# A change to a kernel

A Trainium2 kernel in raw Bass. Each change is traced through the code before it is run; then its result is given, and at the end why.

## The inputs

From the reference program:

~~~python
kernel_name = 'mk_decoder_preln_d2_seqx_r8_e7a213'
~~~

The reference program's inputs, by name, type and shape:

~~~text
x: float32 [2, 512, 128]
ctx_1024: float32 [2, 77, 128]
mask_BxSxS2_bk1: bool [2, 512, 77]
mask_Bx1x1xS2_if1: int32 [2, 1, 1, 77]
L0_attn_W_in: float32 [384, 128]
L0_attn_W_out: float32 [128, 128]
L0_attn_W_g1: float32 [128, 128]
L0_attn_W_g2: float32 [128, 128]
L0_attn_ln_w: float32 [128]
L0_xattn_Wq: float32 [128, 128]
L0_xattn_bq: float32 [128]
L0_xattn_Wk: float32 [128, 128]
L0_xattn_bk: float32 [128]
L0_xattn_Wv: float32 [128, 128]
L0_xattn_bv: float32 [128]
L0_xattn_Wo: float32 [128, 128]
L0_xattn_bo: float32 [128]
L0_ffn_Wr: float32 [128, 8]
L0_ffn_br: float32 [8]
L0_ffn_W1: float32 [8, 128, 256]
L0_ffn_W3: float32 [8, 128, 256]
L0_ffn_W2: float32 [8, 256, 128]
L1_attn_Wq: float32 [128, 128]
L1_attn_bq: float32 [128]
L1_attn_Wk: float32 [128, 128]
L1_attn_bk: float32 [128]
L1_attn_Wv: float32 [128, 128]
L1_attn_bv: float32 [128]
L1_xattn_Wq: float32 [128, 128]
L1_xattn_bq: float32 [128]
L1_xattn_Wk: float32 [128, 128]
L1_xattn_bk: float32 [128]
L1_xattn_Wv: float32 [128, 128]
L1_xattn_bv: float32 [128]
L1_xattn_Wo: float32 [128, 128]
L1_xattn_bo: float32 [128]
L1_ffn_Wr: float32 [128, 8]
L1_ffn_W1: float32 [8, 128, 512]
L1_ffn_b1: float32 [8, 512]
L1_ffn_W2: float32 [8, 512, 128]
L1_ffn_b2: float32 [8, 128]
~~~

## The kernel

This version passes the check below. Parts that the changes do not touch are left out, as marked.

~~~python
from collections import namedtuple
from contextlib import ExitStack
import numpy as np
import concourse.bass as bass
from concourse import mybir
ALU = mybir.AluOpType
ACT = mybir.ActivationFunctionType
AX = mybir.AxisListType
F32 = mybir.dt.float32
BF16 = mybir.dt.bfloat16
U32 = mybir.dt.uint32
I32 = mybir.dt.int32
U8 = mybir.dt.uint8
B, S, D = 2, 512, 128
P = 128
TPB = S // P
NT = B * TPB
KEYS, H, HD = 77, 16, 8
HK = H * KEYS
NCH = -(-HK // P)
LASTR = HK - (NCH - 1) * P
NHC = 3
E0, I0 = 8, 256
C0 = I0 // P
E1, I1 = 8, 512
C1 = I1 // P
CAP = int(S / E1 * 1.25)
LEVELS = 8
EPS = 1e-5
BIG = 1024.0
HEADS_OF_BANK = (6, 6, 4)
HEAD_BASE = (0, 6, 12)
HLO = [min(P * c // KEYS, H - NHC) for c in range(NCH)]
XSCALE = float(HD) ** -0.5
ASCALE = float(D) ** -0.5
LN_X, LN_GLA, LN_X0, LN_F0, LN_ATT, LN_X1, LN_F1 = range(7)
LN_AT = {kb: n for n, kb in enumerate([
    (LN_X, 0), (LN_X, 1), (LN_GLA, 0), (LN_GLA, 1), (LN_X0, 0), (LN_X0, 1), (LN_F0, 0), (LN_F0, 1),
    (LN_ATT, 0), (LN_X1, 0), (LN_ATT, 1), (LN_X1, 1), (LN_F1, 0), (LN_F1, 1)])}
LN_BEFORE = [[LN_AT[LN_X0, 1] + 1 + (i > 6) for i in range(NT + 2)],
             [LN_AT[LN_ATT, 1] + 1 + (i > 3) + (i > 6) for i in range(NT + 2)]]
UNITS = [(b, e) for b in range(B) for e in range(E0)]
LEVEL_BANK = ((5, 6), (7, 4))
VREP_BANK = (3, 1)
A_TILES = ((0,), (1, 3), (2,))
A_COLS = (S, S, 2 * P)
A_PLACE = {0: (0, 0), 1: (1, 0), 3: (1, 3 * P), 2: (2, 0)}
def columns(*parts):
    at, out = 0, {}
    for name, n in parts:
        out[name] = (at, n)
        at += n
    return out, at
EARLY, EARLY_N = columns(("win", 3 * D), ("wg1", D), ("wg2", D), ("wout", D), ("lnw", 1), ("ident", P))
GLA_MASK_N = LEVELS * P
WORK, WORK_N = columns(
# ... lines 57 to 64 left out
HALF, HALF_N = columns(("ident", P), ("below", P), ("ones", P), ("future", P), ("maskout", HK))
def program(nc, x, early, glamask, work, half, padmask, keymask, keyrows, ffn0, ffn1, out):
    ctx = ExitStack()
    with ctx:
        def sb(name, shape, dt=F32):
            return ctx.enter_context(nc.sbuf_tensor(name, shape, dt))
        X = sb("X", [P, NT, D])
        N = sb("N", [P, NT, D])
        nT = sb("nT", [P, NT * P])
# ... lines 74 to 82 left out
        def wk(name, lo=0, n=None):
            at, size = WORK[name]
            return work_sb[:, at + lo:at + (size if n is None else lo + n)]
        def ea(name, lo=0, n=None):
            at, size = EARLY[name]
            return early_sb[:, at + lo:at + (size if n is None else lo + n)]
        def hf(name, rows=P):
            at, size = HALF[name]
            return half_sb[0:rows, at:at + size].bitcast(BF16)
# ... lines 92 to 118 left out
        heads = sb("heads", [P, H, HD])
        headsT = sb("headsT", [P, P])
# ... lines 121 to 124 left out
        two = sb("two", [P, 3, NT])
        sel = sb("sel", [P, 2, NT, E0])
        coef = sb("coef", [P, NT, E0])
# ... lines 128 to 145 left out
        bank = [ctx.enter_context(nc.psum_tensor(f"bank{i}", [P, 512], F32)) for i in range(8)]
# ... lines 147 to 159 left out
        s = namedtuple("Signals", names)(*[ctx.enter_context(nc.semaphore(n)) for n in names])
# ... lines 161 to 163 left out
        ident = ea("ident")
        def total(level, b):
            if level == 0:
                return seq(decay, b)
            at = sum(NT * P >> i for i in range(1, level))
            n = S >> level
            return totals[:, at + b * n:at + (b + 1) * n]
# ... lines 171 to 216 left out
            def add_bias(l, b):
                pool.wait_ge(s.normed, LN_AT[LN_X1 if l else LN_X0, b] + 1)
                xs = X[:, b * TPB:(b + 1) * TPB, :]
                bo = wk("bo1" if l else "bo0").rearrange("p (one d) -> p one d", one=1).broadcast_to([P, TPB, D])
                pool.tensor_tensor(xs, xs, bo, ALU.add).then_inc(s.x_bias, 1)
            def attention(b):
                pool.wait_ge(s.a_max, b + 1)
                pool.partition_all_reduce(gmax[:, b:b + 1], amax[:, b, 3:4], P, bass.bass_isa.ReduceOp.max).then_inc(s.a_gmax, 1)
                pool.wait_ge(s.a_sum, b + 1)
                pool.partition_all_reduce(gsum[:, b:b + 1], asum[:, b, 3:4], P, bass.bass_isa.ReduceOp.add).then_inc(s.a_gsum, 1)
# ... lines 227 to 241 left out
        def _(act):
            def ln_rstd(k, b):
                i = LN_AT[k, b]
                act.wait_ge(s.moments, i + 1)
                if i:
                    act.wait_ge(s.normed, i)
                act.activation(logvar[:, :], moments[:, :, 1], ACT.Ln, bias=tiny[:, 0:1]).then_inc(s.logvar, 1)
                act.wait_ge(s.logvar, i + 1)
                act.activation(rstd[:, :], logvar[:, :], ACT.Exp, scale=-0.5).then_inc(s.rstd, 1)
            def ln_out(k, b, scale=1.0):
                act.wait_ge(s.turned, LN_AT[k, b] + 1)
                act.activation(seq(nT, b), bank[7][:, :], ACT.Copy, scale=scale).then_inc(s.nT, 1)
            act.wait_ge(s.setup, 1)
            act.preload_act_table_set("natural_log_exp_and_others")
# ... lines 256 to 279 left out
            for b in range(B):
                ln_rstd(LN_GLA, b)
                ln_out(LN_GLA, b, scale=ea("lnw"))
            def query(l, b):
                act.wait_ge(s.q_mm, 2 * l + b + 1)
                act.activation(seq(qT, b), bank[5][:, :], ACT.Identity, bias=wk(f"bq{l}")).then_inc(s.qT_ready, 1)
            def attention(b, part):
                if part == 0:
                    act.wait_ge(s.a_qk, 2 * b + 1)
                    act.activation(seq(aqT, b), bank[5][:, :], ACT.Identity, bias=wk("abq")).then_inc(s.a_q, 1)
                elif part == 1:
                    act.wait_ge(s.a_qk, 2 * b + 2)
                    act.activation(seq(akT, b), bank[5][:, :], ACT.Identity, bias=wk("abk")).then_inc(s.a_k, 1)
                elif part < 5:
                    k = part - 2
                    act.wait_ge(s.a_score, 3 * b + k + 1)
                    act.copy(expo[:, b, k, 0:A_COLS[k]], bank[5][:, 0:A_COLS[k]]).then_inc(s.a_raw, 1)
                else:
                    act.wait_ge(s.a_gmax, b + 1)
                    act.mul(nmax[:, b:b + 1], gmax[:, b:b + 1], -ASCALE).then_inc(s.a_nmax, 1)
                    act.wait_ge(s.a_nmax, b + 1)
                    for k, n in enumerate(A_COLS):
                        act.activation(expo[:, b, k, 0:n], expo[:, b, k, 0:n], ACT.Exp, bias=nmax[:, b:b + 1],
                                       scale=ASCALE, accum_out=asum[:, b, k:k + 1]).then_inc(s.a_exp, 1)
            def router_exp(b):
                cf = coef[:, b * TPB:(b + 1) * TPB, :]
                act.wait_ge(s.b_shift, b + 1)
                act.activation(cf, cf, ACT.Exp).then_inc(s.b_exp, 1)
            def cross(l):
                for i in range(NT + 2):
                    if i >= 2:
                        g = l * NT + i - 2
                        act.wait_ge(s.hT, g + 1)
                        act.activation(headsT[:, :], bank[7][:, 0:P], ACT.Identity, bias=wk(f"bv{l}")).then_inc(s.hT_ready, 1)
                    if 1 <= i <= NT:
                        g = l * NT + i - 1
                        if g:
                            act.wait_ge(s.pv, g)
                        for k in range(3):
                            act.wait_ge(s.pT, 3 * g + k + 1)
                            pt = bank[3 + (3 * g + k) % 2]
                            if k < 2:
                                act.copy(ptT[:, 4 * k:4 * k + 4, :].rearrange("p c q -> p (c q)"), pt[:, :]).then_inc(s.pT_ready, 1)
                            else:
                                act.copy(ptT[:, 8, :], pt[:, 0:P])
                                act.copy(ptT[0:LASTR, 9, :], pt[0:LASTR, P:2 * P]).then_inc(s.pT_ready, 1)
                    if i < NT:
                        g = l * NT + i
                        act.wait_ge(s.probs_ready, 3 * g + 3)
                        act.activation(probs[:, g % 2, :], probs[:, g % 2, :], ACT.Exp, scale=XSCALE).then_inc(s.exp_ready, 1)
                    if l == 0:
                        if i == 1:
                            ln_rstd(LN_X0, 1)
                            ln_out(LN_X0, 1)
                            query(0, 1)
                        if i == 6:
                            ln_rstd(LN_F0, 0)
                            ln_out(LN_F0, 0)
                    else:
                        if i == 0:
                            attention(1, 0)
                            attention(1, 1)
                        if i == 1:
                            for part in range(2, 5):
                                attention(1, part)
                        if i == 2:
                            attention(1, 5)
                        if i == 3:
                            ln_rstd(LN_X1, 1)
                            ln_out(LN_X1, 1)
                            query(1, 1)
                        if i == 6:
                            ln_rstd(LN_F1, 0)
                            ln_out(LN_F1, 0)
                        if i == 8:
                            router_exp(0)
            ln_rstd(LN_X0, 0)
            ln_out(LN_X0, 0)
            query(0, 0)
            cross(0)
            act.wait_ge(s.diff, 1)
            act.activation(two[:, 1, 0:TPB], two[:, 0, 0:TPB], ACT.Exp).then_inc(s.ediff, 1)
            ln_rstd(LN_F0, 1)
            ln_out(LN_F0, 1)
            act.wait_ge(s.diff, 2)
            act.activation(two[:, 1, TPB:NT], two[:, 0, TPB:NT], ACT.Exp).then_inc(s.ediff, 1)
            for i in range(len(UNITS)):
                for u in range(C0 * i, C0 * i + C0):
                    act.wait_ge(s.gu, u + 1)
                    if u >= 2:
                        act.wait_ge(s.hid, u - 1)
                    act.activation(gact[:, u % 2, :], bank[2 * (u % 2)][:, :], ACT.Silu).then_inc(s.act, 1)
                if i == E0 + 1:
                    act.preload_act_table_set("natural_log_exp_and_others")
                    ln_rstd(LN_ATT, 0)
                    ln_out(LN_ATT, 0)
                if i == E0 + 2:
                    attention(0, 0)
                    attention(0, 1)
                if i == E0 + 3:
                    for part in range(2, 5):
                        attention(0, part)
                if i == E0 + 4:
                    attention(0, 5)
                if i == E0 + 6:
                    act.preload_act_table_set("natural_log_exp_and_others")
                    ln_rstd(LN_X1, 0)
                    ln_out(LN_X1, 0)
                if i == E0 + 7:
                    query(1, 0)
            act.preload_act_table_set("natural_log_exp_and_others")
            ln_rstd(LN_ATT, 1)
            ln_out(LN_ATT, 1)
            cross(1)
            ln_rstd(LN_F1, 1)
            ln_out(LN_F1, 1)
            def dispatched(b):
                for hf_ in range(2):
                    act.wait_ge(s.xd, 2 * b + hf_ + 1)
                    act.copy(xd[:, 4 * hf_:4 * hf_ + 4, b, :],
                             bank[hf_][:, 0:4 * CAP].rearrange("p (e c) -> p e c", e=4)).then_inc(s.xd_ready, 1)
            def weights_turned(b):
                for e in range(E1):
                    act.wait_ge(s.dpT, b * E1 + e + 1)
                    act.copy(dpT[:, b, e, :], bank[2 + e % 2][0:CAP, :]).then_inc(s.dpT_ready, 1)
# ... lines 405 to 410 left out
        def _(dve):
            def ln_moments(k, b, src):
                i = LN_AT[k, b]
                if i:
                    dve.wait_ge(s.normed, i)
                for j in range(TPB):
                    last = dve.bn_stats(stats[:, j, :], src[:, b * TPB + j, :])
                last.then_inc(s.stats, 1)
                dve.wait_ge(s.stats, i + 1)
                for j in range(TPB):
                    last = dve.bn_aggr(moments[:, j, :], stats[:, j, :])
                last.then_inc(s.moments, 1)
            def ln_norm(k, b, src):
                i = LN_AT[k, b]
                dve.wait_ge(s.rstd, i + 1)
                if i:
                    dve.wait_ge(s.turned, i)
                for j in range(TPB):
                    last = dve.tensor_scalar(N[:, b * TPB + j, :], src[:, b * TPB + j, :], moments[:, j, 0:1],
                                             rstd[:, j:j + 1], ALU.subtract, ALU.mult)
                last.then_inc(s.normed, 1)
            def ln(k, b, src):
                ln_moments(k, b, src)
                ln_norm(k, b, src)
# ... lines 435 to 524 left out
            def router(k, b):
                n = B * k + b
                tb = slice(b * TPB, (b + 1) * TPB)
                dve.wait_ge(s.r_mm, n + 1)
                lg = bank[5][:, 0:TPB * E0].rearrange("p (j e) -> p j e", j=TPB)
                if k == 0:
                    dve.tensor_tensor(logits[:, tb, :], lg, wk("br0").rearrange("p (one e) -> p one e", one=1).broadcast_to([P, TPB, E0]),
                                      ALU.add).then_inc(s.logit, 1)
                else:
                    dve.tensor_copy(logits[:, tb, :], lg).then_inc(s.logit, 1)
                dve.wait_ge(s.logit, n + 1)
                for j in range(TPB):
                    last = dve.max(top[:, b * TPB + j, :], logits[:, b * TPB + j, :])
                last.then_inc(s.top, 1)
                dve.wait_ge(s.top, n + 1)
                if k == 0:
                    dve.tensor_tensor(two[:, 0, tb], top[:, tb, 1], top[:, tb, 0], ALU.subtract).then_inc(s.diff, 1)
                else:
                    dve.tensor_tensor(coef[:, tb, :], logits[:, tb, :], top[:, tb, 0:1].broadcast_to([P, TPB, E1]),
                                      ALU.subtract).then_inc(s.b_shift, 1)
                for j in range(TPB):
                    last = dve.max_index(topi[:, b * TPB + j, :], top[:, b * TPB + j, :], logits[:, b * TPB + j, :])
                last.then_inc(s.topi, 1)
                dve.wait_ge(s.topi, n + 1)
                dve.tensor_copy(topf[:, tb, :], topi[:, tb, 0:2]).then_inc(s.topf, 1)
                dve.wait_ge(s.topf, n + 1)
                ex = wk("experts").rearrange("p (one e) -> p one e", one=1).broadcast_to([P, TPB, E0])
                for r in range(2):
                    last = dve.tensor_tensor(sel[:, r, tb, :], ex, topf[:, tb, r:r + 1].broadcast_to([P, TPB, E0]), ALU.is_equal)
                last.then_inc(s.eq1, 1)
                dve.wait_ge(s.eq1, n + 1)
            def softmax_two(b):
                tb = slice(b * TPB, (b + 1) * TPB)
                dve.wait_ge(s.ediff, b + 1)
                dve.tensor_scalar(two[:, 2, tb], two[:, 1, tb], 1.0, None, ALU.add).then_inc(s.one, 1)
                dve.wait_ge(s.one, b + 1)
                dve.reciprocal(two[:, 0, tb], two[:, 2, tb]).then_inc(s.w1, 1)
                dve.wait_ge(s.w1, b + 1)
                dve.tensor_tensor(two[:, 2, tb], two[:, 0, tb], two[:, 1, tb], ALU.mult).then_inc(s.w2, 1)
                dve.wait_ge(s.w2, b + 1)
                for r, w in ((0, 0), (1, 2)):
                    last = dve.tensor_tensor(sel[:, r, tb, :], sel[:, r, tb, :],
                                             two[:, w, tb].rearrange("p (j one) -> p j one", one=1).broadcast_to([P, TPB, E0]), ALU.mult)
                last.then_inc(s.coef_p, 1)
                dve.wait_ge(s.coef_p, b + 1)
                dve.tensor_tensor(coef[:, tb, :], sel[:, 0, tb, :], sel[:, 1, tb, :], ALU.add).then_inc(s.coef, 1)
            def chosen(b):
                tb = slice(b * TPB, (b + 1) * TPB)
                dve.tensor_tensor(selh[:, tb, :], sel[:, 0, tb, :], sel[:, 1, tb, :], ALU.add).then_inc(s.selh, 1)
# ... lines 574 to 594 left out
            def attention(b, part):
                if part == 0:
                    dve.wait_ge(s.a_v, b + 1)
                    dve.tensor_tensor(av_sb[:, b * TPB:(b + 1) * TPB, :], bank[5][:, :].rearrange("p (j d) -> p j d", j=TPB),
                                      wk("abv").rearrange("p (one d) -> p one d", one=1).broadcast_to([P, TPB, D]),
                                      ALU.add).then_inc(s.av_ready, 1)
                elif part == 1:
                    for k, n in enumerate(A_COLS):
                        dve.wait_ge(s.a_raw, 3 * b + k + 1)
                        dve.tensor_reduce(amax[:, b, k:k + 1], expo[:, b, k, 0:n], AX.X, ALU.max).then_inc(s.a_pmax, 1)
                    dve.wait_ge(s.a_pmax, 3 * b + 3)
                    dve.tensor_reduce(amax[:, b, 3:4], amax[:, b, 0:3], AX.X, ALU.max).then_inc(s.a_max, 1)
                elif part == 2:
                    dve.wait_ge(s.a_exp, 3 * b + 3)
                    dve.tensor_reduce(asum[:, b, 3:4], asum[:, b, 0:3], AX.X, ALU.add).then_inc(s.a_sum, 1)
                else:
                    dve.wait_ge(s.a_gsum, b + 1)
                    dve.reciprocal(rtot[:, b:b + 1], gsum[:, b:b + 1]).then_inc(s.a_rtot, 1)
                    dve.wait_ge(s.a_rtot, b + 1)
                    dve.wait_ge(s.a_pv, b + 1)
                    xs = X[:, b * TPB:(b + 1) * TPB, :].rearrange("p j d -> p (j d)")
                    dve.scalar_tensor_tensor(out=xs, in0=bank[5][:, :], scalar=rtot[:, b:b + 1], in1=xs,
                                             op0=ALU.mult, op1=ALU.add).then_inc(s.x_att, 1)
            def cross(l):
                for i in range(NT + 2):
                    if i < NT:
# ... lines 621 to 623 left out
                        for k, (n, h0) in enumerate(zip(HEADS_OF_BANK, HEAD_BASE)):
                            dve.wait_ge(s.score, 3 * g + k + 1)
                            sc = bank[k][:, 0:n * KEYS].rearrange("p (h k) -> p h k", h=n)
                            dve.tensor_reduce(rowmax[:, h0:h0 + n], sc, AX.X, ALU.max).then_inc(s.rmax, 1)
                            dve.wait_ge(s.rmax, 3 * g + k + 1)
                            dve.tensor_tensor(
# ... lines 630 to 632 left out
                    if 1 <= i <= NT:
                        g = l * NT + i - 1
                        dve.wait_ge(s.pv, g + 1)
                        pvv = bank[6][:, 0:H * (HD + 1)].rearrange("p (h f) -> p h f", h=H)
                        if g:
                            dve.wait_ge(s.heads_r, g)
                        dve.reciprocal(rsum[:, :], pvv[:, :, HD]).then_inc(s.rsum_r, 1)
                        dve.wait_ge(s.rsum_r, g + 1)
                        if g:
                            dve.wait_ge(s.hT, g)
                        dve.tensor_tensor(heads[:, :, :], pvv[:, :, 0:HD],
                                          rsum[:, :].rearrange("p (h one) -> p h one", one=1).broadcast_to([P, H, HD]),
                                          ALU.mult).then_inc(s.heads_r, 1)
                    if i >= 2:
                        g = l * NT + i - 2
                        dve.wait_ge(s.wo, g + 1)
                        dve.wait_ge(s.x_bias, B * l + (i - 2) // TPB + 1)
                        dve.tensor_tensor(X[:, i - 2, :], X[:, i - 2, :], bank[7][:, P:2 * P], ALU.add).then_inc(s.x_res, 1)
                    if l == 0:
                        if i == 0:
# ... lines 653 to 656 left out
                        if i == 5:
                            dve.wait_ge(s.x_res, TPB)
                            ln_moments(LN_F0, 0, X)
                        if i == 6:
                            ln_norm(LN_F0, 0, X)
                        if i == 7:
                            router(0, 0)
                    else:
                        if i == 0:
                            attention(1, 0)
                        if i == 1:
                            attention(1, 1)
                        if i == 2:
                            attention(1, 2)
                            attention(1, 3)
                            dve.wait_ge(s.x_att, B)
                            ln_moments(LN_X1, 1, X)
                        if i == 3:
                            ln_norm(LN_X1, 1, X)
                        if i == 5:
                            dve.wait_ge(s.x_res, NT + TPB)
                            ln_moments(LN_F1, 0, X)
                        if i == 6:
                            ln_norm(LN_F1, 0, X)
                        if i == 7:
                            router(1, 0)
                            chosen(0)
            cross(0)
            softmax_two(0)
            dve.wait_ge(s.x_res, NT)
            ln(LN_F0, 1, X)
            router(0, 1)
            softmax_two(1)
            dve.wait_ge(s.coef, B)
            for i in range(len(UNITS) + 1):
                if i < len(UNITS):
                    for c in range(C0):
# ... lines 694 to 705 left out
                        last = dve.scalar_tensor_tensor(out=X[:, t, :], in0=bank[4][:, j * P:(j + 1) * P],
                                                        scalar=coef[:, t, e:e + 1], in1=X[:, t, :], op0=ALU.mult, op1=ALU.add)
                    last.then_inc(s.x_ffn, 1)
                if i == E0:
                    dve.wait_ge(s.x_ffn, E0)
                    ln_moments(LN_ATT, 0, X)
                if i == E0 + 1:
                    ln_norm(LN_ATT, 0, X)
                if i == E0 + 2:
                    attention(0, 0)
                if i == E0 + 3:
                    attention(0, 1)
                if i == E0 + 4:
                    attention(0, 2)
                if i == E0 + 5:
                    attention(0, 3)
                    dve.wait_ge(s.x_att, 1)
                    ln_moments(LN_X1, 0, X)
                if i == E0 + 6:
                    ln_norm(LN_X1, 0, X)
            dve.wait_ge(s.x_ffn, len(UNITS))
            ln(LN_ATT, 1, X)
            cross(1)
            dve.wait_ge(s.x_res, 2 * NT)
            ln_moments(LN_F1, 1, X)
            softmax_all(0)
# ... lines 732 to 735 left out
            for e in range(E1 + 1):
# ... lines 737 to 746 left out
                if e >= 1:
                    for b in range(B):
# ... lines 749 to 752 left out
                        dve.tensor_tensor(y1[:, (e - 1) % 2, b, :], bank[4 + b][0:CAP, 0:D],
                                          wk("b2", (e - 1) * D, D)[0:CAP, :], ALU.add).then_inc(s.y_ready, 1)
            for b in range(B):
                dve.wait_ge(s.comb, E1 + b)
# ... lines 757 to 759 left out
        def _(pe):
            def mm(o, l, r, start=True, stop=True, **kw):
                return pe.matmul(o, lhsT=l, rhs=r, start=start, stop=stop, **kw)
            def ln(k, b, residuals=0):
                i = LN_AT[k, b]
                pe.wait_ge(s.normed, i + 1)
                if i:
                    pe.wait_ge(s.nT, i)
                if residuals:
                    pe.wait_ge(s.x_res, residuals)
                for j in range(TPB):
                    last = pe.transpose(bank[7][:, j * P:(j + 1) * P], N[:, b * TPB + j, :], ident)
                last.then_inc(s.turned, 1)
            def turned(k, b):
                pe.wait_ge(s.nT, LN_AT[k, b] + 1)
            pe.wait_ge(s.early_in, 16)
            ln(LN_X, 0)
            for b in range(B):
                turned(LN_X, b)
                if b:
                    pe.wait_ge(s.k_ready, b)
                mm(bank[1][:, :], ea("win", 2 * D, D), seq(nT, b)).then_inc(s.p_lg, 1)
                if b:
                    pe.wait_ge(s.q_ready, b)
                mm(bank[0][:, :], ea("win", D, D), seq(nT, b)).then_inc(s.p_q, 1)
                if b:
                    pe.wait_ge(s.g1_ready, b)
# ... lines 787 to 857 left out
            for b in range(B):
# ... lines 859 to 862 left out
                last.then_inc(s.p_out, 1)
            def query(l, b):
                turned(LN_X1 if l else LN_X0, b)
                mm(bank[5][:, :], wk(f"wq{l}"), seq(nT, b)).then_inc(s.q_mm, 1)
            def router(l, b):
                turned(LN_F1 if l else LN_F0, b)
                for j in range(TPB):
                    last = mm(bank[5][:, j * E0:(j + 1) * E0], tile(nT, b * TPB + j), wk(f"wr{l}"))
                last.then_inc(s.r_mm, 1)
            def attention(b, part):
                if part == 0:
                    turned(LN_ATT, b)
                    mm(bank[5][:, :], wk("aq"), seq(nT, b)).then_inc(s.a_qk, 1)
                elif part == 1:
                    pe.wait_ge(s.a_q, b + 1)
                    mm(bank[5][:, :], wk("ak"), seq(nT, b)).then_inc(s.a_qk, 1)
                elif part == 2:
                    pe.wait_ge(s.a_k, b + 1)
                    for j in range(TPB):
                        last = mm(bank[5][:, j * P:(j + 1) * P], tile(nT, b * TPB + j), wk("av"))
                    last.then_inc(s.a_v, 1)
                elif part < 6:
                    k = part - 3
                    if k == 0:
                        pe.wait_ge(s.av_ready, b + 1)
                    else:
                        pe.wait_ge(s.a_raw, 3 * b + k)
                    for kt in A_TILES[k]:
                        at, n, q0 = A_PLACE[kt][1], S - kt * P, b * S + kt * P
                        o = bank[5][:, at:at + n]
                        mm(o[:, 0:P], tile(akT, b * TPB + kt), aqT[:, q0:q0 + P], stop=False)
                        last = mm(o[:, 0:P], hf("ident"), hf("future"), start=False)
                        if n > P:
                            last = mm(o[:, P:n], tile(akT, b * TPB + kt), aqT[:, q0 + P:q0 + n])
                    last.then_inc(s.a_score, 1)
                else:
                    pe.wait_ge(s.a_exp, 3 * b + 3)
                    for j in range(TPB):
                        for kt in range(j + 1):
                            k, at = A_PLACE[kt]
                            c = at + (j - kt) * P
                            last = mm(bank[5][:, j * P:(j + 1) * P], expo[:, b, k, c:c + P], av_sb[:, b * TPB + kt, :],
                                      start=(kt == 0), stop=(kt == j))
                    last.then_inc(s.a_pv, 1)
            def cross(l):
                for i in range(NT + 2):
# ... lines 909 to 918 left out
                            mm(o, tile(qT, i), kblk[:, l, b, cols], stop=False)
                            mT = tile(maskT0, i) if l == 0 else maskT1[:, b, :]
                            mm(o, mT, hf("maskout", KEYS)[:, cols], start=False).then_inc(s.score, 1)
                    if i >= 2:
                        g = l * NT + i - 2
                        pe.wait_ge(s.heads_r, g + 1)
                        if g:
                            pe.wait_ge(s.x_res, g)
                        pe.wait_ge(s.nT, LN_BEFORE[l][i])
                        pe.transpose(bank[7][:, 0:P], heads[:, :, :].rearrange("p h f -> p (h f)"), ident).then_inc(s.hT, 1)
                    if 1 <= i <= NT:
                        g, b = l * NT + i - 1, (i - 1) // TPB
                        pe.wait_ge(s.exp_ready, g + 1)
                        for k in range(3):
                            n = 3 * g + k
                            if n >= 2:
                                pe.wait_ge(s.pT_ready, n - 1)
                            for c in range(4 * k, min(4 * k + 4, NCH)):
                                rows = P if c < NCH - 1 else LASTR
                                last = pe.transpose(bank[3 + n % 2][0:rows, (c % 4) * P:(c % 4 + 1) * P],
                                                    probs[:, g % 2, c * P:c * P + rows], ident)
                            last.then_inc(s.pT, 1)
                        if g:
                            pe.wait_ge(s.heads_r, g)
                        for c in range(NCH):
                            if c % 4 == 0:
# ... lines 945 to 947 left out
                            last = mm(bank[6][:, lo:lo + NHC * (HD + 1)], ptT[0:rows, c, :],
                                      vblk[0:rows, l, b, c * NHC:(c + 1) * NHC, :].rearrange("p h f -> p (h f)"),
                                      start=(c == 0), stop=(c == NCH - 1), skip_group_check=True)
                        last.then_inc(s.pv, 1)
                    if i >= 2:
                        g = l * NT + i - 2
                        pe.wait_ge(s.hT_ready, g + 1)
                        mm(bank[7][:, P:2 * P], headsT[:, :], wk(f"wo{l}")).then_inc(s.wo, 1)
                    done = l * NT + max(i - 1, 0)
                    if l == 0:
                        if i == 1:
                            ln(LN_X0, 1, done)
                            query(0, 1)
                        if i == 6:
                            ln(LN_F0, 0, done)
                            router(0, 0)
                    else:
                        if i == 0:
                            for part in range(3):
                                attention(1, part)
                        if i == 1:
                            for part in range(3, 6):
                                attention(1, part)
                        if i == 2:
                            attention(1, 6)
                        if i == 3:
                            ln(LN_X1, 1, done)
                            query(1, 1)
                        if i == 6:
                            ln(LN_F1, 0, done)
                            router(1, 0)
                        if i == 8:
                            positions(0)
            def positions(b):
                pe.wait_ge(s.selh, b + 1)
                for j in range(TPB):
                    for i in range(j + 1):
                        last = mm(bank[5][:, j * E1:(j + 1) * E1], hf("below") if i == j else hf("ones"), selh[:, b * TPB + i, :],
                                  start=(i == 0), stop=(i == j))
                last.then_inc(s.pos, 1)
# ... lines 988 to 996 left out
            for i in range(len(UNITS) + 1):
# ... lines 998 to 1003 left out
                        for m in range(2):
                            last = mm(bank[2 * (u % 2) + m][:, :], ffn0_sb[:, e, m, c * P:(c + 1) * P], seq(nT, b))
                        last.then_inc(s.gu, 1)
                if i == 0:
                    ln(LN_F0, 1, NT)
                    pe.wait_ge(s.logit, 1)
                    router(0, 1)
                if i >= 1:
                    b, e = UNITS[i - 1]
                    pe.wait_ge(s.hid, C0 * i)
                    if i >= 2:
                        pe.wait_ge(s.x_ffn, i - 1)
                    for j in range(TPB):
                        for c in range(C0):
                            last = mm(bank[4][:, j * P:(j + 1) * P], hid[:, (i - 1) % 2, c, j * P:(j + 1) * P],
                                      ffn0_sb[:, e, 2, c * P:(c + 1) * P], start=(c == 0), stop=(c == C0 - 1))
                    last.then_inc(s.down, 1)
                if i == E0 + 1:
                    ln(LN_ATT, 0)
                    pe.wait_ge(s.logit, 2)
                if i == E0 + 2:
                    for part in range(3):
                        attention(0, part)
                if i == E0 + 3:
                    for part in range(3, 6):
                        attention(0, part)
                if i == E0 + 4:
                    attention(0, 6)
                if i == E0 + 6:
                    ln(LN_X1, 0)
                if i == E0 + 7:
                    query(1, 0)
            ln(LN_ATT, 1)
            cross(1)
            ln(LN_F1, 1, 2 * NT)
            def dispatch(b):
                pe.wait_ge(s.disp, (b + 1) * TPB)
                for half_ in range(2):
                    if b:
                        pe.wait_ge(s.xd_ready, half_ + 1)
                    for j in range(TPB):
                        t = b * TPB + j
                        last = mm(bank[half_][:, 0:4 * CAP], N[:, t, :],
                                  disp[:, t, 4 * half_:4 * half_ + 4, :].rearrange("p e c -> p (e c)"), start=(j == 0), stop=(j == TPB - 1))
                    last.then_inc(s.xd, 1)
            def turn_weights(b):
                pe.wait_ge(s.wdisp, (b + 1) * TPB)
                for e in range(E1):
                    n = b * E1 + e
                    if n >= 2:
                        pe.wait_ge(s.dpT_ready, n - 1)
                    for j in range(TPB):
                        last = pe.transpose(bank[2 + e % 2][0:CAP, j * P:(j + 1) * P], wdisp[:, b * TPB + j, e, :], ident)
                    last.then_inc(s.dpT, 1)
            pe.wait_ge(s.slot, 1)
            router(1, 1)
            dispatch(0)
            pe.wait_ge(s.logit, 4)
            positions(1)
            turn_weights(0)
# ... lines 1064 to 1096 left out
def constants():
# ... lines 1098 to 1102 left out
        key, query = r[:, None] // seg, r[None, :] // seg
# ... lines 1104 to 1111 left out
    def put(name, a):
        at, n = HALF[name]
        half[:a.shape[0], at:at + n] = a
# ... lines 1115 to 1118 left out
    put("maskout", np.tile(-1e18 * np.eye(KEYS), (1, H)))
    return levels.reshape(P, -1), head, rows.reshape(P, -1), both, (half.view(np.uint32) >> 16).astype(np.uint16)
def kernel(**a):
# ... lines 1122 to 1127 left out
    def pack(index, total, values):
        out = np.zeros((P, total), np.float32)
        for name, (at, n) in index.items():
            out[:, at:at + n] = values[name]
        return out
# ... lines 1133 to 1135 left out
    ctxT = [np.tile(a["ctx_1024"][b].T, (1, 3)) for b in range(B)]
# ... lines 1137 to 1160 left out
    args = [nc.dram_tensor(f"in_{n}", v.shape, mybir.dt.from_np(v.dtype), kind="ExternalInput").ap() for n, v in arrays.items()]
    out = nc.dram_tensor("out", (B, S, D), F32, kind="ExternalOutput").ap()
# ... lines 1163 to 1166 left out
~~~

## The check

Each version is built for the chip and then run in the instruction-level simulator with its race detector on. The run must end, and the outputs must be finite and agree with the reference within bounds. A version can fail by a data race, a semaphore race, a deadlock, NaN or inf, wrong values, a read of memory that it has not written, or a refusal by the build. The simulator fills memory that was never written with NaN and refuses most reads of bytes that still belong to an earlier tile.

## Change 1, to the kernel above

~~~diff
--- before.py
+++ after.py
@@ -307,15 +307,30 @@
                 act.activation(cf, cf, ACT.Exp).then_inc(s.b_exp, 1)
             def cross(l):
                 for i in range(NT + 2):
-                    if i >= 2:
-                        g = l * NT + i - 2
-                        act.wait_ge(s.hT, g + 1)
-                        act.activation(headsT[:, :], bank[7][:, 0:P], ACT.Identity, bias=wk(f"bv{l}")).then_inc(s.hT_ready, 1)
-                    if 1 <= i <= NT:
-                        g = l * NT + i - 1
-                        if g:
-                            act.wait_ge(s.pv, g)
-                        for k in range(3):
+                    if l == 0:
+                        if i == 2:
+                            ln_out(LN_X0, 1)
+                        if i == 3:
+                            query(0, 1)
+                        if i == 7:
+                            ln_out(LN_F0, 0)
+                    else:
+                        if i == 1:
+                            attention(1, 2)
+                        if i == 2:
+                            attention(1, 4)
+                            attention(1, 5)
+                        if i == 7:
+                            ln_out(LN_F1, 0)
+                    for k in range(3):
+                        if k == 2 and i >= 2:
+                            g = l * NT + i - 2
+                            act.wait_ge(s.hT, g + 1)
+                            act.activation(headsT[:, :], bank[7][:, 0:P], ACT.Identity, bias=wk(f"bv{l}")).then_inc(s.hT_ready, 1)
+                        if 1 <= i <= NT:
+                            g = l * NT + i - 1
+                            if g and k == 0:
+                                act.wait_ge(s.pv, g)
                             act.wait_ge(s.pT, 3 * g + k + 1)
                             pt = bank[3 + (3 * g + k) % 2]
                             if k < 2:
@@ -328,29 +343,23 @@
                         act.wait_ge(s.probs_ready, 3 * g + 3)
                         act.activation(probs[:, g % 2, :], probs[:, g % 2, :], ACT.Exp, scale=XSCALE).then_inc(s.exp_ready, 1)
                     if l == 0:
-                        if i == 1:
+                        if i == 0:
                             ln_rstd(LN_X0, 1)
-                            ln_out(LN_X0, 1)
-                            query(0, 1)
-                        if i == 6:
+                        if i == 5:
                             ln_rstd(LN_F0, 0)
-                            ln_out(LN_F0, 0)
-                    else:
+                    if l == 1:
+                        if i == 5:
+                            ln_rstd(LN_F1, 0)
                         if i == 0:
+                            ln_out(LN_ATT, 1)
                             attention(1, 0)
                             attention(1, 1)
                         if i == 1:
-                            for part in range(2, 5):
-                                attention(1, part)
-                        if i == 2:
-                            attention(1, 5)
+                            attention(1, 3)
                         if i == 3:
                             ln_rstd(LN_X1, 1)
                             ln_out(LN_X1, 1)
                             query(1, 1)
-                        if i == 6:
-                            ln_rstd(LN_F1, 0)
-                            ln_out(LN_F1, 0)
                         if i == 8:
                             router_exp(0)
             ln_rstd(LN_X0, 0)
@@ -360,36 +369,45 @@
             act.wait_ge(s.diff, 1)
             act.activation(two[:, 1, 0:TPB], two[:, 0, 0:TPB], ACT.Exp).then_inc(s.ediff, 1)
             ln_rstd(LN_F0, 1)
-            ln_out(LN_F0, 1)
-            act.wait_ge(s.diff, 2)
-            act.activation(two[:, 1, TPB:NT], two[:, 0, TPB:NT], ACT.Exp).then_inc(s.ediff, 1)
             for i in range(len(UNITS)):
                 for u in range(C0 * i, C0 * i + C0):
                     act.wait_ge(s.gu, u + 1)
                     if u >= 2:
                         act.wait_ge(s.hid, u - 1)
                     act.activation(gact[:, u % 2, :], bank[2 * (u % 2)][:, :], ACT.Silu).then_inc(s.act, 1)
-                if i == E0 + 1:
+                    if (i, u % C0) == (E0 + 2, 0):
+                        attention(0, 0)
+                    if (i, u % C0) == (E0 + 2, 1):
+                        attention(0, 1)
+                    if (i, u % C0) == (E0 + 3, 0):
+                        attention(0, 2)
+                    if (i, u % C0) == (E0 + 3, 1):
+                        attention(0, 3)
+                    if (i, u % C0) == (E0 + 4, 0):
+                        attention(0, 4)
+                    if (i, u % C0) == (E0 + 6, 1):
+                        ln_out(LN_X1, 0)
+                    if (i, u % C0) == (E0 + 7, 1):
+                        query(1, 0)
+                if i == 1:
+                    ln_out(LN_F0, 1)
+                if i == 2:
+                    act.preload_act_table_set("natural_log_exp_and_others")
+                    act.wait_ge(s.diff, 2)
+                    act.activation(two[:, 1, TPB:NT], two[:, 0, TPB:NT], ACT.Exp).then_inc(s.ediff, 1)
+                if i == E0:
                     act.preload_act_table_set("natural_log_exp_and_others")
                     ln_rstd(LN_ATT, 0)
+                if i == E0 + 1:
                     ln_out(LN_ATT, 0)
-                if i == E0 + 2:
-                    attention(0, 0)
-                    attention(0, 1)
-                if i == E0 + 3:
-                    for part in range(2, 5):
-                        attention(0, part)
                 if i == E0 + 4:
+                    act.preload_act_table_set("natural_log_exp_and_others")
                     attention(0, 5)
-                if i == E0 + 6:
+                if i == E0 + 5:
                     act.preload_act_table_set("natural_log_exp_and_others")
                     ln_rstd(LN_X1, 0)
-                    ln_out(LN_X1, 0)
-                if i == E0 + 7:
-                    query(1, 0)
             act.preload_act_table_set("natural_log_exp_and_others")
             ln_rstd(LN_ATT, 1)
-            ln_out(LN_ATT, 1)
             cross(1)
             ln_rstd(LN_F1, 1)
             ln_out(LN_F1, 1)
@@ -659,35 +677,31 @@
                             ln_moments(LN_F0, 0, X)
                         if i == 6:
                             ln_norm(LN_F0, 0, X)
-                        if i == 7:
+                        if i == 8:
                             router(0, 0)
                     else:
                         if i == 0:
                             attention(1, 0)
-                        if i == 1:
+                        if i == 2:
                             attention(1, 1)
-                        if i == 2:
                             attention(1, 2)
+                        if i == 3:
                             attention(1, 3)
                             dve.wait_ge(s.x_att, B)
-                            ln_moments(LN_X1, 1, X)
-                        if i == 3:
-                            ln_norm(LN_X1, 1, X)
+                            ln(LN_X1, 1, X)
                         if i == 5:
                             dve.wait_ge(s.x_res, NT + TPB)
                             ln_moments(LN_F1, 0, X)
                         if i == 6:
                             ln_norm(LN_F1, 0, X)
-                        if i == 7:
+                        if i == 8:
                             router(1, 0)
                             chosen(0)
             cross(0)
             softmax_two(0)
             dve.wait_ge(s.x_res, NT)
             ln(LN_F0, 1, X)
-            router(0, 1)
-            softmax_two(1)
-            dve.wait_ge(s.coef, B)
+            dve.wait_ge(s.coef, 1)
             for i in range(len(UNITS) + 1):
                 if i < len(UNITS):
                     for c in range(C0):
@@ -706,18 +720,21 @@
                         last = dve.scalar_tensor_tensor(out=X[:, t, :], in0=bank[4][:, j * P:(j + 1) * P],
                                                         scalar=coef[:, t, e:e + 1], in1=X[:, t, :], op0=ALU.mult, op1=ALU.add)
                     last.then_inc(s.x_ffn, 1)
+                if i == 2:
+                    router(0, 1)
+                if i == 3:
+                    softmax_two(1)
+                    dve.wait_ge(s.coef, B)
                 if i == E0:
                     dve.wait_ge(s.x_ffn, E0)
                     ln_moments(LN_ATT, 0, X)
-                if i == E0 + 1:
                     ln_norm(LN_ATT, 0, X)
                 if i == E0 + 2:
                     attention(0, 0)
-                if i == E0 + 3:
+                if i == E0 + 4:
                     attention(0, 1)
-                if i == E0 + 4:
+                if i == E0 + 5:
                     attention(0, 2)
-                if i == E0 + 5:
                     attention(0, 3)
                     dve.wait_ge(s.x_att, 1)
                     ln_moments(LN_X1, 0, X)
@@ -919,17 +936,43 @@
                             mm(o, tile(qT, i), kblk[:, l, b, cols], stop=False)
                             mT = tile(maskT0, i) if l == 0 else maskT1[:, b, :]
                             mm(o, mT, hf("maskout", KEYS)[:, cols], start=False).then_inc(s.score, 1)
-                    if i >= 2:
-                        g = l * NT + i - 2
-                        pe.wait_ge(s.heads_r, g + 1)
-                        if g:
-                            pe.wait_ge(s.x_res, g)
-                        pe.wait_ge(s.nT, LN_BEFORE[l][i])
-                        pe.transpose(bank[7][:, 0:P], heads[:, :, :].rearrange("p h f -> p (h f)"), ident).then_inc(s.hT, 1)
-                    if 1 <= i <= NT:
-                        g, b = l * NT + i - 1, (i - 1) // TPB
-                        pe.wait_ge(s.exp_ready, g + 1)
-                        for k in range(3):
+                    done = l * NT + max(i - 2, 0)
+                    if l == 0:
+                        if i == 2:
+                            ln(LN_X0, 1, done)
+                        if i == 3:
+                            query(0, 1)
+                        if i == 7:
+                            ln(LN_F0, 0, done)
+                        if i == 8:
+                            router(0, 0)
+                    else:
+                        if i == 0:
+                            ln(LN_ATT, 1)
+                            for part in range(3):
+                                attention(1, part)
+                        if i == 1:
+                            attention(1, 3)
+                        if i == 2:
+                            attention(1, 5)
+                        if i == 3:
+                            attention(1, 6)
+                        if i == 7:
+                            ln(LN_F1, 0, done)
+                        if i == 8:
+                            router(1, 0)
+                    for k in range(3):
+                        if k == 2 and i >= 2:
+                            g = l * NT + i - 2
+                            pe.wait_ge(s.heads_r, g + 1)
+                            if g:
+                                pe.wait_ge(s.x_res, g)
+                            pe.wait_ge(s.nT, LN_BEFORE[l][i])
+                            pe.transpose(bank[7][:, 0:P], heads[:, :, :].rearrange("p h f -> p (h f)"), ident).then_inc(s.hT, 1)
+                        if 1 <= i <= NT:
+                            g, b = l * NT + i - 1, (i - 1) // TPB
+                            if k == 0:
+                                pe.wait_ge(s.exp_ready, g + 1)
                             n = 3 * g + k
                             if n >= 2:
                                 pe.wait_ge(s.pT_ready, n - 1)
@@ -938,6 +981,8 @@
                                 last = pe.transpose(bank[3 + n % 2][0:rows, (c % 4) * P:(c % 4 + 1) * P],
                                                     probs[:, g % 2, c * P:c * P + rows], ident)
                             last.then_inc(s.pT, 1)
+                    if 1 <= i <= NT:
+                        g, b = l * NT + i - 1, (i - 1) // TPB
                         if g:
                             pe.wait_ge(s.heads_r, g)
                         for c in range(NCH):
@@ -953,29 +998,12 @@
                         g = l * NT + i - 2
                         pe.wait_ge(s.hT_ready, g + 1)
                         mm(bank[7][:, P:2 * P], headsT[:, :], wk(f"wo{l}")).then_inc(s.wo, 1)
-                    done = l * NT + max(i - 1, 0)
-                    if l == 0:
+                    if l == 1:
                         if i == 1:
-                            ln(LN_X0, 1, done)
-                            query(0, 1)
-                        if i == 6:
-                            ln(LN_F0, 0, done)
-                            router(0, 0)
-                    else:
-                        if i == 0:
-                            for part in range(3):
-                                attention(1, part)
-                        if i == 1:
-                            for part in range(3, 6):
-                                attention(1, part)
-                        if i == 2:
-                            attention(1, 6)
+                            attention(1, 4)
                         if i == 3:
-                            ln(LN_X1, 1, done)
+                            ln(LN_X1, 1, l * NT + i - 1)
                             query(1, 1)
-                        if i == 6:
-                            ln(LN_F1, 0, done)
-                            router(1, 0)
                         if i == 8:
                             positions(0)
             def positions(b):
@@ -1004,10 +1032,30 @@
                         for m in range(2):
                             last = mm(bank[2 * (u % 2) + m][:, :], ffn0_sb[:, e, m, c * P:(c + 1) * P], seq(nT, b))
                         last.then_inc(s.gu, 1)
-                if i == 0:
-                    ln(LN_F0, 1, NT)
-                    pe.wait_ge(s.logit, 1)
-                    router(0, 1)
+                        if (i, c) == (1, 1):
+                            ln(LN_F0, 1, NT)
+                        if (i, c) == (2, 1):
+                            pe.wait_ge(s.logit, 1)
+                            router(0, 1)
+                        if (i, c) == (E0 + 1, 1):
+                            ln(LN_ATT, 0)
+                            pe.wait_ge(s.logit, 2)
+                        if (i, c) == (E0 + 2, 0):
+                            attention(0, 0)
+                        if (i, c) == (E0 + 2, 1):
+                            attention(0, 1)
+                        if (i, c) == (E0 + 3, 0):
+                            attention(0, 3)
+                        if (i, c) == (E0 + 3, 1):
+                            attention(0, 4)
+                        if (i, c) == (E0 + 4, 0):
+                            attention(0, 5)
+                        if (i, c) == (E0 + 5, 1):
+                            attention(0, 6)
+                        if (i, c) == (E0 + 6, 1):
+                            ln(LN_X1, 0)
+                        if (i, c) == (E0 + 7, 1):
+                            query(1, 0)
                 if i >= 1:
                     b, e = UNITS[i - 1]
                     pe.wait_ge(s.hid, C0 * i)
@@ -1018,22 +1066,8 @@
                             last = mm(bank[4][:, j * P:(j + 1) * P], hid[:, (i - 1) % 2, c, j * P:(j + 1) * P],
                                       ffn0_sb[:, e, 2, c * P:(c + 1) * P], start=(c == 0), stop=(c == C0 - 1))
                     last.then_inc(s.down, 1)
-                if i == E0 + 1:
-                    ln(LN_ATT, 0)
-                    pe.wait_ge(s.logit, 2)
                 if i == E0 + 2:
-                    for part in range(3):
-                        attention(0, part)
-                if i == E0 + 3:
-                    for part in range(3, 6):
-                        attention(0, part)
-                if i == E0 + 4:
-                    attention(0, 6)
-                if i == E0 + 6:
-                    ln(LN_X1, 0)
-                if i == E0 + 7:
-                    query(1, 0)
-            ln(LN_ATT, 1)
+                    attention(0, 2)
             cross(1)
             ln(LN_F1, 1, 2 * NT)
             def dispatch(b):
~~~

### Trace

1. Hunks in order.
 - ACT `cross`: `ln_out`/`query`/`attention` move ahead of the k loop or to other i. The headsT copy moves to k == 2 (bank 7, `hT`, `pT`).
 - ACT tail of `cross`: `ln_rstd` moves earlier, and `ln_out(LN_ATT, 1)` moves into i == 0 of l == 1.
 - ACT units loop: `attention(0, *)`, `ln_out` and `query` are spread over (i, u % C0). The second softmax Exp moves to i == 2.
 - DVE `cross`: routers go to i == 8, and `attention(1, *)` and LN_X1,1 shift.
 - DVE units: `router(0, 1)` goes to i == 2, `softmax_two(1)` to i == 3, LN_ATT,0 norm to i == E0, and attention shifts.
 - PE `cross`: `ln`, `query`, `router` and `attention` go before the k loop, except `attention(1, 4)`, `ln(LN_X1, 1, ...)` and `query(1, 1)`, and the heads transpose to k == 2 (banks 3, 4, 5, 7).
 - PE units: the side work of bank 5 and bank 7 moves inside `for c`, ahead of the `down` matmuls. `attention(0, 2)` stays after them.

2. Numbers. LN_AT gives X0: 4, 5; F0: 6, 7; ATT,0: 8; X1,0: 9; ATT,1: 10; X1,1: 11; F1: 12, 13. LN_BEFORE[0] is 6 for i <= 6 and 7 after. LN_BEFORE[1] is 11 up to i = 3, then 12, then 13 from i = 7. E0 = 8, C0 = 2, and there are 16 units.

3. `cross(0)`, LN_X0,1. ACT runs `ln_rstd` at the end of i = 0. PE runs `ln(LN_X0, 1, 0)` at i = 2, waiting normed 6 and nT 5. Does the heads transpose of i = 2 overwrite bank 7 while ACT reads it? It waits `s.nT, LN_BEFORE[l][i]` = 6, and `ln_out(LN_X0, 1)` opens ACT's i = 2, so it is ordered. The DVE lines that normalise this entry are left out and untouched. `query(0, 1)` runs at i = 3 on both engines, ahead of the scores of i = 4, the first to use batch 1 of qT.

4. The k loop. At i = 2 PE issues pT 4 and 5, then the heads transpose, then waits pT_ready 4 for k = 2. ACT takes pT for k = 0 and 1, then hT, then pT for k = 2, which is the same order. `g` is reset to `l * NT + i - 1` after the heads branch in both engines. Can headsT be overwritten under its reader? hT for g waits `s.x_res, g`, which follows wo of g - 1. At i = 9 only the heads branch runs. The order holds.

5. LN_F0,0. DVE moments run at i = 5 once x_res is 4, and ACT `ln_rstd` comes at the end of i = 5. The norm is at i = 6. PE `ln` runs at i = 7 with done = 5, so wo of g = 4 has been consumed. The heads transpose of i = 7 waits nT 7, which ACT gives at the start of i = 7. The router at i = 8 waits nT 7, and bank 5's earlier reader (ACT's `query`) precedes that increment on ACT's FIFO queue.

6. Units, first trips. DVE finishes `ln(LN_F0, 1, X)` before the loop (normed 8) and needs only coef 1. PE at (1, 1) transposes with normed 8, nT 7, x_res 8. ACT gives nT 8 at the end of i = 1. PE at (2, 1) waits `s.logit, 1` and runs the router. DVE takes it at the end of i = 2, after the unit 1 residual, and diff reaches 2. ACT's Exp at the end of i = 2 gives ediff 2, and DVE consumes it at i = 3. Nothing here needs a later instruction of the waiting engine.

7. Middle trip, i = 8 and 9. DVE at i = 8 waits x_ffn 8, computes moments, and waits rstd 9. ACT's `ln_rstd(LN_ATT, 0)` at the end of i = 8 supplies it. normed is 9 before i = 9. PE's `ln(LN_ATT, 0)` at (9, 1) needs normed 9, already met without any help from that trip's `down`. The WAR on batch 0 of nT closes through `turned`: PE matmuls complete in program order.

8. Attention, i = 10 to 13. PE (10,0) aq, ACT (10,0) aqT; PE (10,1) waits a_q 1; a_v follows after `down`. The scores at (11,0), (11,1), (12,0) wait av_ready 1, a_raw 1, a_raw 2, each met by ACT at the matching place. DVE's max at the end of i = 12 and Pool's gmax feed `attention(0, 5)` at the end of ACT's i = 12, giving a_exp 3. PE's `attention(0, 6)` at (13, 1) waits a_exp 3, which comes from the previous trip's end, so `down` of trip 13 still gets issued. DVE then runs parts 2 and 3 at the end of i = 13, and `ln_moments(LN_X1, 0, X)`. ACT's `ln_rstd(LN_X1, 0)` closes its i = 13 with rstd 10.

9. Trip i = 14. PE now has `if (i, c) == (E0 + 6, 1): ln(LN_X1, 0)` inside `for c`, so it precedes the `if i >= 1` block. In `ln`, `pe.wait_ge(s.normed, i + 1)` is normed >= 10. Who makes normed 10? Only DVE's `if i == E0 + 6: ln_norm(LN_X1, 0, X)`, which the diff leaves where it was. That line comes after the residual block ending `last.then_inc(s.x_ffn, 1)` in the same trip.

10. Does that residual block depend on PE's `down` of trip 14? It reads `bank[4]`, which PE writes in trip i for `UNITS[i - 1]` with `last.then_inc(s.down, 1)`. The DVE line holding the wait is among those left out, but its place can be pinned. At i == E0 DVE waits `s.x_ffn, E0` on its own queue, so by the end of trip 8 it must have issued eight residuals. The loop runs to len(UNITS) + 1 like PE's. Hence trip i handles unit i - 1, and trip 14 needs the 14th `down`. Unit 13's `down` could not come in an earlier PE trip: `pe.wait_ge(s.hid, C0 * i)` and that matmul group sit in PE's i = 14.

11. The loop closes. PE at (14, 1) waits normed 10 before issuing the 14th `down`. DVE in trip 14 waits for that `down` before its residual, and only afterwards issues `ln_norm(LN_X1, 0, X)`, which makes normed 10. normed stands at 9 (LN_ATT,0) and no other engine increments it. ACT at (14, 1) sits in `ln_out(LN_X1, 0)` waiting turned 10, so it breaks nothing. In the old order `ln(LN_X1, 0)` followed the `down` group, which the move discarded. The cycle does not depend on timing.

12. Remaining places, briefly. PE (15,1) `query(1, 0)` waits nT 10, beyond the stop. In `cross(1)`, `ln(LN_ATT, 1)` at i = 0 is paired with ACT's `ln_out(LN_ATT, 1)` at the end of i = 0. PE parts 3 to 6 at i = 1 to 3 pair with ACT parts 2 to 5. None of it is reached. Parts of `cross`, and all of `softmax_all`, are left out and do not bear on the cycle.

13. Weighing. Steps 3 to 8 show no earlier race or wrong value. The cycle of step 11 is met on every schedule, in unit trip 14, when PE waits for normed 10 and DVE for the 14th `down`. The forecast is a deadlock.

Verdict before the run: it deadlocks (chance of passing: 3 in 100).

### Result

The version deadlocked.

~~~text
DeadlockException: Deadlock detected!
simulate(): machine quiescent with 14 timeline(s) still parked — deadlock:
  Core 0: DVE waits for PE, PE waits for DVE.
  Core 0: DVE is stuck at I-1411 (EventSemaphore, just before kernel.py:720): down (Sem185) is 13 and must be >= 14. PE I-2795 (Matmult, kernel.py:779) would add 1, but comes 13 instructions after I-2781, where PE is stuck; 2 more instructions would add to it.
  Core 0: PE is stuck at I-2781 (EventSemaphore, just before kernel.py:788): normed (Sem114) is 9 and must be >= 10. DVE I-1421 (TensorScalarPtr, kernel.py:447) would add 1, but comes 9 instructions after I-1411, where DVE is stuck; 4 more instructions would add to it.
  Core 0: PL is stuck at I-152 (TensorTensor, kernel.py:221): normed (Sem114) is 9 and must be >= 10. DVE I-1421 (TensorScalarPtr, kernel.py:447) would add 1, but comes 9 instructions after I-1411, where DVE is st
~~~

## Trying a fix

Step 11 found it: down is 13, needing 14, for DVE; normed is 9, needing 10, for PE and Pool. The norm belongs in DVE's E0 + 5. Same slip in cross(1), i == 2: ACT's attention(1, 5) before pT_ready 28 awaits DVE's maximum, behind pv 10.

~~~diff
--- before.py
+++ after.py
@@ -320,5 +320,4 @@
                         if i == 2:
                             attention(1, 4)
-                            attention(1, 5)
                         if i == 7:
                             ln_out(LN_F1, 0)
@@ -357,4 +356,6 @@
                         if i == 1:
                             attention(1, 3)
+                        if i == 2:
+                            attention(1, 5)
                         if i == 3:
                             ln_rstd(LN_X1, 1)
@@ -739,5 +740,4 @@
                     dve.wait_ge(s.x_att, 1)
                     ln_moments(LN_X1, 0, X)
-                if i == E0 + 6:
                     ln_norm(LN_X1, 0, X)
             dve.wait_ge(s.x_ffn, len(UNITS))
~~~

ACT's rstd 10 closes trip 13, so normed 10 precedes PE's wait. In cross(1), ACT now copies the turned probabilities before attention(1, 5); PE can reach pv 10, DVE a_max 2, and ACT a_exp 6 before PE's part 6 at i == 3. No count changes. The remaining risk is the first-time run of cross(1), whose score and probability waits are partly left out; the printed order closes, so a pass is likely. Chance of passing: 87 in 100.

The patched version passed the check.

The run confirms that the patched version, not run on a chip, ends with right outputs. It cures the fault and keeps the change's other moves. DVE now waits for rstd 10 in trip 13 instead of starting trip 14 first. ACT's `attention(1, 5)` no longer precedes the k loop of i = 2. Neither move was tested alone, so the second ring rests on the printed code.

## Why change 1 failed

A wait moved ahead of a producer is safe only if the increment that it waits for does not itself depend on that producer. The rule comes from the code and the message. In the passing kernel PE issued the `down` group of trip 14 before `ln(LN_X1, 0)`, so the DVE norm behind that trip's residual was safe.

The second ring, in `cross(1)`, was not shown by a run of its own. Its rule is the same, over four engines: ACT waits for Pool, Pool for DVE, DVE for PE's pv 10, and PE for ACT's pT_ready 28. ACT's `attention(1, 5)` waits a_gmax 2, which Pool gives after DVE's a_max 2. In the passing kernel ACT called it behind its k loop, and DVE took the maximum at i == 1. Change 1 moved the call ahead of the k loop and the maximum to i == 2, behind pv 10.

The Trainium skill, in its page Debugging Trainium Hangs, names unsatisfiable semaphore waits as a cause of hangs, so a chip would hang too.

The trace in hindsight. Steps 9 to 11 decided it, by the right cause. One detail of step 8 is false: it says that ACT meets all three score waits, but av_ready 1 comes from DVE's `attention(0, 0)` at the end of its trip 10; ACT gives only a_raw 1 and 2. The forecast does not rest on it.

Step 10 inferred the place of the `down` wait, whose line is left out, from the printed lines; the message settles it.

Step 12 was too brief: "pair with ACT parts 2 to 5" checks that partners exist but not their order, and so misses the second ring at i = 2 of `cross(1)`. The failing run stopped before it. The patched version does not have it, since `attention(1, 5)` now follows the k loop.

To carry over. When work with a wait is moved ahead of a producer, or an increment is moved behind a wait on one, check that the increment waited for does not depend on that very producer, through any chain of engines. Check every moved call this way, including those beyond the first stop.
